# A change to a kernel

A Trainium2 kernel in raw Bass. Each change is traced through the code before it is run; then its result is given, and at the end why.

## The inputs

From the reference program:

~~~python
kernel_name = 'mk_decoder_preln_d1_seqx_r8_06d996'
~~~

The reference program's inputs, by name, type and shape:

~~~text
x: float32 [4, 256, 256]
ctx_1024: float32 [4, 256, 128]
L0_attn_Wq: float32 [256, 256]
L0_attn_Wk: float32 [256, 256]
L0_attn_Wv: float32 [256, 256]
L0_attn_Wo: float32 [256, 256]
L0_xattn_Wq: float32 [128, 128]
L0_xattn_bq: float32 [128]
L0_xattn_Wk: float32 [128, 128]
L0_xattn_bk: float32 [128]
L0_ffn_router_w: float32 [256, 64]
L0_ffn_router_bias: float32 [64]
L0_ffn_wg: float32 [64, 256, 64]
L0_ffn_wu: float32 [64, 256, 64]
L0_ffn_wd: float32 [64, 64, 256]
L0_ffn_swg: float32 [2, 256, 256]
L0_ffn_swu: float32 [2, 256, 256]
L0_ffn_swd: float32 [2, 256, 256]
~~~

## The kernel

This version passes the check below. Parts that the changes do not touch are left out, as marked.

~~~python
from contextlib import ExitStack
import concourse.bass as bass
from concourse import mybir
P = 128
ALU = mybir.AluOpType
ACT = mybir.ActivationFunctionType
F32 = mybir.dt.float32
BF16 = mybir.dt.bfloat16
I32 = mybir.dt.int32
U32 = mybir.dt.uint32
AX = mybir.AxisListType
HEADS = 16
EPS = 1e-5
TOP = 4
MASKED = -1e30
PARTS = 6
MISC_BANKS = 4
GROUP = 8
Y_SLOTS = 4
PT_SLOTS = 8
ROW_SLOTS = TOP
SKIPPED = 8192
def head(k, h):
    stages = [("probs", k, h)]
    if h % 2 == 1:
        stages.append(("causal", k, h // 2))
    if h % 4 == 1 and h > 4:
        stages.append(("pv", k, h // 4 - 1))
    return stages
def stage_order(batches):
    last = batches - 1
    order = [("ln1_stats", 0), ("ln1_apply", 0), ("x_turn", 0), ("qk", 0, 0), ("stack_parts", 0, 0), ("qk", 0, 1), ("stack_parts", 0, 1),
             ("x_weights",)]
# ... lines 34 to 44 left out
        after = {0: [("o_turn", k - 2)], 2: [("wo", k - 2), ("ln2_stats", k - 2)], 5: [("ln2_apply", k - 2)], 6: [("ln2_turn", k - 2)],
                 8: [("xattn", k - 2), ("ln3_stats", k - 2)], 11: [("ln3_apply", k - 2)], 12: [("ln3_turn", k - 2)],
                 14: [("router", k - 2)], 15: [("router_exp", k - 2)]}
# ... lines 48 to 55 left out
        if k >= 1:
            order.append(("pv", k - 1, HEADS // 4 - 1))
    a, b = last - 1, last
    order += [("m_turn", b), ("o_back", a, 0), ("o_back", a, 1), ("ctx_turn", b), ("o_turn", a), ("hot", a - 1), ("ctx_qk", b)]
    after = {0: [("choose", a - 1)], 1: [("wo", a), ("ln2_stats", a)], 3: [("energy", b)], 5: [("energy_exp", b)], 6: [("ln2_apply", a)], 7: [("ln2_turn", a)],
             8: [("att_scale", b)], 10: [("xattn", a), ("ln3_stats", a)], 12: [("att_turn", b)], 15: [("ln3_apply", a)]}
    for h in range(HEADS):
        order += head(b, h) + after.get(h, [])
    order += [("pv", b, HEADS // 4 - 1), ("ln3_turn", a), ("o_back", b, 0), ("o_back", b, 1), ("router", a), ("o_turn", b), ("router_exp", a),
              ("wo", b), ("ln2_stats", b), ("hot", a), ("sh_up", 0), ("ln2_apply", b), ("choose", a), ("ln2_turn", b), ("xattn", b),
              ("ln3_stats", b), ("sh_up", 1), ("ln3_apply", b), ("ln3_turn", b), ("router", b), ("router_exp", b), ("hot", b), ("sh_up", 2),
              ("choose", b),
              ("rank",), ("starts",), ("tiles",), ("positions",)]
    order += [("rows", 0), ("sh_up", 3), ("rows", 1)] + [("sh_down", T) for T in range(4)] + [("rows", 2)]
    for j in range(4):
        order += [("sh_up", 4 + j), ("rows", 3 + j)]
    order += [("rows", 7)] + [("sh_down", T) for T in range(4, 8)]
    return order
IN_MISC = ("x_weights", "x_turn", "qk", "v", "m_turn", "ctx_turn", "ctx_qk", "stack", "energy", "att_turn",
           "o_back", "o_turn", "wo", "ln2_turn", "xattn", "ln3_turn", "router", "pv", "sh_down", "rank", "starts", "tiles")
def decoder_layer(nc, x, ctx, wq, wk, wv, wo, xwq, xbq, xwk, xbk, rw, rb, wg, wu, wd, swg, swu, swd, out):
    B, S, D = x.shape
    C = ctx.shape[2]
    E, _, F = wg.shape
    SH, _, HS = swg.shape
    DK = D // HEADS
    N = B * S
    NT = N // P
    TB = S // P
    DC = D // P
    HC = SH * HS // P
    PAIRS = N * TOP
    MAX_TILES = -(-(PAIRS // P + E) // GROUP) * GROUP
    MIN_LAST = (PAIRS // P - 1) // GROUP
    MAX_LAST = MAX_TILES // GROUP - 1
    ROW = D + 2
    SCALE = float(DK) ** -0.5
    assert TB == 2 and DC == 2 and C == P and HEADS * DK == D and F * 2 == P and D == 2 * P and HC == 4
    ORDER = stage_order(B)
    NORM = {s[0][:3] + str(s[1]): i for i, s in enumerate([s for s in ORDER if s[0].endswith("_stats")])}
    MISC = {s: i for i, s in enumerate([s for s in ORDER if s[0] in IN_MISC])}
    with ExitStack() as stack:
        def sb(name, shape, dt=F32):
            return stack.enter_context(nc.sbuf_tensor("sb_" + name, shape, dt))
        def sem(name):
            return stack.enter_context(nc.semaphore(name))
        def bank(name):
            return stack.enter_context(nc.psum_tensor("ps_" + name, [P, 512], F32))
        score_banks = [bank("s0"), bank("s1")]
        prob_banks = [bank("p0"), bank("p1")]
        misc = [bank(f"m{i}") for i in range(MISC_BANKS)]
        rows_dram = nc.dram_tensor("rows_scratch", (PAIRS + P, ROW), F32, kind="Internal").ap()
        y_dram = nc.dram_tensor("y_scratch", (PAIRS, D), F32, kind="Internal").ap()
        shared_region = sb("attention_or_down", [P, E * D])
        at = [0]
        def part(words):
            at[0] += words
            return shared_region[:, at[0] - words:at[0]]
# ... lines 114 to 132 left out
        chosen = sb("chosen", [P, NT, TOP, E], BF16)
        o_t = sb("o_t", [P, 4, S])
        tok = sb("tok", [P, TB, D])
        feat = sb("feat", [P, DC, S])
# ... lines 137 to 157 left out
        ones_b = sb("ones_b", [P, P], BF16)
        ones = sb("ones", [P, P])
        before = sb("before", [E, E])
# ... lines 161 to 183 left out
        top_f = sb("top_f", [P, TB, 8])
        r_max = sb("r_max", [P, 2])
        r_sum = sb("r_sum", [P, 2])
        top_s = sb("top_s", [P, TB, TOP])
        top_sum = sb("top_sum", [P, 2])
        chose = sb("chose", [P, NT, E], BF16)
        cnt = sb("cnt", [E, 8])
        cnt_i = sb("cnt_i", [E, 1], I32)
        cnt_q = sb("cnt_q", [P, 1], I32)
        wide = o_flat[0:E, 0:3 * P].rearrange("p (r c) -> p r c", r=3)
        in_tile = o_flat[0:E, 384:384 + 2 * MAX_TILES].rearrange("p (r c) -> p r c", r=2)
        tile_f = o_flat[:, 640:640 + 2 * MAX_TILES].rearrange("p (r c) -> p r c", r=2)
        rank_sb = feat[:, :, :].rearrange("p c t -> p (c t)").rearrange("p (t e) -> p t e", t=NT)
        penalty = sb("penalty", [P, MAX_TILES])
        tile_i = sb("tile_i", [P, 2 * MAX_TILES + 1], I32)
        pos_i = sb("pos_i", [P, NT * TOP], I32)
        prod = tok[:, :, :].rearrange("p t (k e) -> p t k e", k=TOP)
        exp_hot = wq_flat[:, 1024:1536].rearrange("p (t k e) -> p t k e", t=TB, k=TOP)
        pos_f = sb("pos_f", [P, NT * TOP])
        row_in = early[:, 0:GROUP * ROW].rearrange("p (s r) -> p s r", s=GROUP)
        y_out = o_flat[:, 0:Y_SLOTS * D].rearrange("p (s n) -> p s n", s=Y_SLOTS)
        xt_in = wq_flat[:, 0:2 * D].rearrange("p (s c t) -> p s c t", s=2, c=DC)
        sil_in = wq_flat[:, 512:640].rearrange("p (s f) -> p s f", s=2)
        h_in = wq_flat[:, 640:768].rearrange("p (s f) -> p s f", s=2)
        ht_in = wq_flat[0:F, 768:1024].rearrange("p (s t) -> p s t", s=2)
# ... lines 209 to 215 left out
        ctx_in = sem("ctx_in")
        misc_full = [sem(f"misc_full{i}") for i in range(MISC_BANKS)]
        misc_free = [sem(f"misc_free{i}") for i in range(MISC_BANKS)]
        (consts, ident_ok, var_ok, rstd_ok, ln1_ok, tok_ok, feat_ok, xt_ok, part1_ok, rest_ok, part2_ok, stk_ok, stk3_ok, stk_used,
         v_ok, stack_ok_d, stack_ok_a, m_part_ok, mt_ok, m_rows, dve, pool, act) = map(sem, (
             "consts", "ident_ok", "var_ok", "rstd_ok", "ln1_ok", "tok_ok", "feat_ok", "xt_ok", "part1_ok", "rest_ok", "part2_ok",
             "stk_ok", "stk3_ok", "stk_used", "v_ok", "stack_ok_d", "stack_ok_a", "m_part_ok", "mt_ok", "m_rows",
             "dve", "pool", "act"))
        (scores_full, scores_used, probs_full, probs_used, causal_ok, pv_done, ot_ok, ctxt_ok, ctxqk_ok, emax_ok, esum_ok, att_ok,
         attt_ok, res_ok, flatt_ok, logits_ok, expd_ok, chose_ok, info_ok) = map(sem, (
             "scores_full", "scores_used", "probs_full", "probs_used", "causal_ok", "pv_done", "ot_ok", "ctxt_ok", "ctxqk_ok",
             "emax_ok", "esum_ok", "att_ok", "attt_ok", "res_ok", "flatt_ok", "logits_ok", "expd_ok", "chose_ok", "info_ok"))
        (up_full, sil_ok, hid_ok, down_done, count_ok, span_ok, tiles_ok, pos_ok, iota_ok, xwt_ok) = map(sem, (
            "up_full", "sil_ok", "hid_ok", "down_done", "count_ok", "span_ok", "tiles_ok", "pos_ok", "iota_ok", "xwt_ok"))
        erec_ok, hot_ok, exp_hot_ok = map(sem, ("erec_ok", "hot_ok", "exp_hot_ok"))
        rows_filled = sem("rows_filled")
        row_sent = [sem(f"row_sent{i}") for i in range(ROW_SLOTS)]
        row_here = [sem(f"row_here{i}") for i in range(GROUP)]
        y_sent = [sem(f"y_sent{i}") for i in range(Y_SLOTS)]
        (turned, xt_here, gu_done, sil_here, h_here, h_turned, ht_here, y_done, y_here, pair_here) = map(sem, (
            "turned", "xt_here", "gu_done", "sil_here", "h_here", "h_turned", "ht_here", "y_done", "y_here", "pair_here"))
        y_loaded = [sem(f"y_loaded{T}") for T in range(NT)]
        sum_ok, stored = sem("sum_ok"), sem("stored")
        def misc_take(eng, s):
            i = MISC[s]
            if i >= MISC_BANKS:
                eng.wait_ge(misc_free[i % MISC_BANKS], i // MISC_BANKS)
            return misc[i % MISC_BANKS]
        def misc_wait(eng, s):
            i = MISC[s]
            eng.wait_ge(misc_full[i % MISC_BANKS], i // MISC_BANKS + 1)
            return misc[i % MISC_BANKS]
        def full(s):
            return misc_full[MISC[s] % MISC_BANKS]
        def free(s):
            return misc_free[MISC[s] % MISC_BANKS]
        def as_bf16(b):
            return b[:, :].bitcast(BF16)
        def key_blocks(blocks, h):
            v = blocks.rearrange("p (a c) -> p a c", a=3)
            return (v[:, 1::-1, :], v[:, 2, :]) if h % 2 == 0 else (v[:, 1:3, :], v[:, 0, :])
        block = stack.enter_context(nc.Block())
        NG = HEADS // 4
        @block.sync
        def _(sp):
# ... lines 261 to 268 left out
            sp.dma_start(x_bias[:, 1:2], xbk.rearrange("(p o) -> p o", o=1)).then_inc(xb_in, 16)
            sp.dma_start(w_o[:, :, :], wo.rearrange("(c p) n -> p c n", p=P)).then_inc(wo_in, 16)
            sp.dma_start(r_w[:, :, :], rw.rearrange("(c p) n -> p c n", p=P)).then_inc(r_in, 16)
            sp.dma_start(r_bias[:, :], rb.rearrange("(o e) -> o e", o=1).broadcast_to([P, E])).then_inc(r_in, 16)
# ... lines 273 to 277 left out
            def load_experts(n):
                nonlocal loads
                for e0, i, w in late[loads:loads + n]:
                    sp.dma_start(gate_up[:, e0:e0 + 8, i, :], w[e0:e0 + 8].rearrange("e (p c) f -> p e (c f)", p=P)).then_inc(gu_in, 16)
                loads += n
# ... lines 283 to 297 left out
            for i in range(ROW_SLOTS):
                sp.wait_ge(row_sent[i], 16 * NT * TOP // ROW_SLOTS)
            sp.wait_ge(tail_in, 16)
            sp.wait_ge(tiles_ok, 1)
            sp.wait_ge(down_done, NT)
            last = nc.sync.value_load(tile_i[0:1, 2 * MAX_TILES:2 * MAX_TILES + 1], min_val=MIN_LAST, max_val=MAX_LAST)
            groups = last + 1
            def load_rows(j, i):
                first = nc.sync.value_load(tile_i[0:1, bass.ds(i + MAX_TILES, 1)], min_val=0, max_val=PAIRS)
                if not isinstance(i, int):
                    sp.wait_ge(turned, i - GROUP + 1)
                    sp.wait_ge(pair_here, i - GROUP + 1)
                sp.dma_start(row_in[:, j, :], rows_dram[bass.ds(first, P), :]).then_inc(row_here[j], 16)
# ... lines 311 to 320 left out
            for T in range(NT):
                sp.wait_ge(sum_ok, T + 1)
                b, t = divmod(T, TB)
                sp.dma_start(out[b, t * P:(t + 1) * P, :], xres[:, T, :]).then_inc(stored, 16)
            sp.wait_ge(stored, 16 * NT)
        @block.tensor
        def _(pe):
            def turn(dst, src, idm, s, last):
                ins = pe.transpose(dst, src, idm)
                if last:
                    ins.then_inc(full(s), 1)
            def turn_feat(s, src):
                b = misc_take(pe, s)
                for c in range(DC):
                    for t in range(TB):
                        turn(b[:, (c * TB + t) * P:(c * TB + t + 1) * P], src[:, t, c * P:(c + 1) * P], ident[:, :], s,
                             c == DC - 1 and t == TB - 1)
            pe.wait_ge(ident_ok, 1)
            for s in ORDER:
# ... lines 340 to 348 left out
                elif stage == "qk":
# ... lines 350 to 354 left out
                    for c in range(DC):
                        ins = pe.matmul(b[:, :], x_t[:, c, t * P:(t + 1) * P], w_qkv[:, c, 0:2 * D], start=c == 0, stop=c == DC - 1)
                    ins.then_inc(full(s), 1)
                elif stage == "v":
                    b = misc_take(pe, s)
                    for t in range(TB):
                        for c in range(DC):
                            ins = pe.matmul(b[:, t * D:(t + 1) * D], x_t[:, c, t * P:(t + 1) * P], w_qkv[:, c, 2 * D:3 * D],
                                            start=c == 0, stop=c == DC - 1)
                    ins.then_inc(full(s), 1)
                elif stage == "stack":
                    k, t, xx, half = a
# ... lines 367 to 371 left out
                    for i in range(8):
                        ins = pe.transpose(b[0:PARTS * DK, i * P:(i + 1) * P],
                                           stk[t][:, xx, half * 8 + i, :, :].rearrange("p r d -> p (r d)"), ident_b[:, :])
                    ins.then_inc(full(s), 1)
                elif stage == "scores":
                    k, h = a
# ... lines 378 to 384 left out
                    R = PARTS * DK
                    pe.matmul(b[:, 0:2 * P], sq[0:R, 0, h, P:2 * P], sq[0:R, 1, h, :], start=True, stop=False, skip_group_check=True)
                    pe.matmul(b[:, 2 * P:3 * P], sq[0:R, 0, h, 0:P], sq[0:R, 1, h, 0:P], start=False, stop=False, skip_group_check=True)
                    pe.matmul(b[:, P:3 * P], ident_b[:, :], mask_b[:, :, :].rearrange("p a b -> p (a b)"),
                              start=False, stop=True, skip_group_check=True).then_inc(scores_full, 1)
                elif stage == "m_turn":
                    k, = a
# ... lines 392 to 395 left out
                elif stage == "probs":
# ... lines 397 to 403 left out
                    R = PARTS * DK + 3
                    first, second = key_blocks(b[:, 0:3 * P], h)
                    pe.matmul(first, sq[0:R, 1, h, 0:P], sq[0:R, 0, h, :], start=True, stop=True, skip_group_check=True)
                    pe.matmul(second, sq[0:R, 1, h, P:2 * P], sq[0:R, 0, h, P:2 * P], start=False, stop=True,
                              skip_group_check=True).then_inc(probs_full, 1)
                elif stage == "pv":
                    k, g = a
# ... lines 411 to 418 left out
                    for j in range(4):
                        h = 4 * g + j
                        ins = pe.matmul(b[32 * j:32 * j + 32, P:2 * P], v_ones[k % 2][:, 1, h, :], key_blocks(pt[:, h % PT_SLOTS, :], h)[1],
                                        start=False, stop=True, skip_group_check=True)
                    ins.then_inc(full(s), 1)
                elif stage == "o_back":
                    k, t = a
# ... lines 426 to 433 left out
                elif stage == "wo":
# ... lines 435 to 439 left out
                    for t in range(TB):
                        for c in range(DC):
                            ins = pe.matmul(b[:, t * D:(t + 1) * D], feat[:, c, t * P:(t + 1) * P], w_o[:, c, :], start=c == 0, stop=c == DC - 1)
                    ins.then_inc(full(s), 1)
                elif stage == "ln2_turn":
                    pe.wait_ge(tok_ok, 2 * a[0] + 2)
# ... lines 446 to 452 left out
                elif stage == "ctx_qk":
                    k, = a
                    pe.wait_ge(ctxt_ok, k + 1)
                    if k == 0:
                        pe.wait_ge(xwt_ok, 1)
                    b = misc_take(pe, s)
                    for i in range(2):
                        ins = pe.matmul(b[:, i * S:(i + 1) * S], x_wt[:, i, :], ctx_t, start=True, stop=True)
                    ins.then_inc(full(s), 1)
                elif stage == "energy":
                    k, = a
                    pe.wait_ge(ctxqk_ok, k + 1)
                    b = misc_take(pe, s)
                    for t in range(TB):
                        ins = pe.matmul(b[:, t * S:(t + 1) * S], ctx_qk[:, 0, t * P:(t + 1) * P], ctx_qk[:, 1, :], start=True, stop=True)
                    ins.then_inc(full(s), 1)
                elif stage == "att_turn":
                    pe.wait_ge(att_ok, a[0] + 1)
                    turn_feat(s, att)
                elif stage == "xattn":
# ... lines 473 to 476 left out
                    for t in range(TB):
                        for c in range(DC):
                            ins = pe.matmul(b[:, t * S:(t + 1) * S], feat[:, c, t * P:(t + 1) * P], att_t[:, k % 2, c, :],
                                            start=c == 0, stop=c == DC - 1)
                    ins.then_inc(full(s), 1)
                elif stage == "ln3_turn":
                    pe.wait_ge(ln1_ok, B + a[0] + 1)
                    turn_feat(s, flat[:, a[0] * TB:(a[0] + 1) * TB, :])
                elif stage == "router":
# ... lines 486 to 490 left out
                    for t in range(TB):
                        T = k * TB + t
                        for c in range(DC):
                            ins = pe.matmul(b[:, t * E:(t + 1) * E], flat_t[:, c, T * P:(T + 1) * P], r_w[:, c, :], start=c == 0, stop=c == DC - 1)
                    ins.then_inc(full(s), 1)
                elif stage == "sh_up":
                    i, = a
# ... lines 498 to 504 left out
                    if i >= 2:
                        pe.wait_ge(hid_ok, i - 1)
                    bg, bu = (score_banks, prob_banks)[i % 2]
                    for b, w in ((bg, sh_g), (bu, sh_u)):
                        for c in range(DC):
                            ins = pe.matmul(b[:, :], w[:, c, j * P:(j + 1) * P], flat_t[:, c, tokens * 512:(tokens + 1) * 512],
                                            start=c == 0, stop=c == DC - 1)
                    ins.then_inc(up_full, 1)
                elif stage == "sh_down":
                    T, = a
                    if T == 0:
                        pe.wait_ge(shd_in, 16 * SH)
                    pe.wait_ge(hid_ok, HC * (T // 4 + 1))
                    b = misc_take(pe, s)
                    for j in range(HC):
                        ins = pe.matmul(b[:, 0:D], hid[:, j, (T % 4) * P:(T % 4 + 1) * P], sh_d[:, j, :], start=j == 0, stop=j == HC - 1)
                    ins.then_inc(full(s), 1)
                elif stage == "rank":
                    pe.wait_ge(chose_ok, B)
                    b = misc_take(pe, s)
                    for T in range(NT):
                        pe.matmul(b[:, T * E:(T + 1) * E], before_b[:, :], chose[:, T, :], start=T == 0, stop=False, skip_group_check=True)
                        for T2 in range(T):
                            ins = pe.matmul(b[:, T * E:(T + 1) * E], ones_b[:, :], chose[:, T2, :], start=False, stop=T2 == NT - 2,
                                            skip_group_check=True)
                    ins.then_inc(full(s), 1)
                elif stage == "starts":
                    b = misc_take(pe, s)
                    for T in range(NT):
                        ins = pe.matmul(b[0:E, 0:1], chose[:, T, :], ones_b[:, 0:1], start=T == 0, stop=T == NT - 1)
                    ins.then_inc(count_ok, 1)
                    pe.wait_ge(span_ok, 1)
                    pe.matmul(b[0:E, 0:1], upto[:, :], cnt[:, 1:2], start=True, stop=True)
                    pe.matmul(b[0:E, 1:2], before[:, :], cnt[:, 0:1], start=True, stop=True)
                    pe.matmul(b[:, 64:64 + E], wide[:, 0, :], before[:, :], start=True, stop=True).then_inc(full(s), 1)
                elif stage == "tiles":
                    pe.wait_ge(span_ok, 2)
                    b = misc_take(pe, s)
                    M = MAX_TILES
                    pe.matmul(b[:, 0:M], ones[0:E, :], in_tile[:, 0, :], start=True, stop=True)
                    pe.matmul(b[:, M:2 * M], wide[:, 1, :], in_tile[:, 1, :], start=True, stop=True)
                    pe.matmul(b[:, 2 * M:3 * M], wide[:, 2, :], in_tile[:, 1, :], start=True, stop=True)
                    pe.matmul(b[:, 3 * M:3 * M + 1], ones[0:E, :], cnt[:, 1:2], start=True, stop=True).then_inc(full(s), 1)
            pe.wait_ge(tiles_ok, 1)
            for i in range(MISC_BANKS):
                pe.wait_ge(misc_free[i], len([u for u in MISC.values() if u % MISC_BANKS == i]))
            pe.wait_ge(hid_ok, 2 * HC)
            pe.wait_ge(gu_in, 16 * 2 * (E // 8))
            pe.wait_ge(dw_in, 16 * (E // 16))
# ... lines 554 to 557 left out
            def read_expert(j, i):
                nc.tensor.reg_load(expert[j], tile_i[0:1, bass.ds(i, 1)])
            def expert_of(j):
                return nc.tensor.snap(expert[j], min_val=0, max_val=E - 1)
            def turn_rows(q, j, i):
                pe.wait_ge(row_here[j], q * 16 + 16)
                rows = row_in[:, j, 0:D].rearrange("p (m c) -> p c m", c=DC)
                pe.transpose(xt_b[j % 2][:, 0:P], rows[:, 0, :], ident[:, :])
                pe.transpose(xt_b[j % 2][:, P:2 * P], rows[:, 1, :], ident[:, :]).then_inc(turned, 1)
            def gate_and_up(j, i):
                e = expert_of(j)
                pe.wait_ge(xt_here, i + 1)
                b = gu_b[j % 2]
                for c in range(DC):
                    ins = pe.matmul(b[:, 0:2 * F], xt_in[:, j % 2, c, :], gate_up[:, bass.ds(e, 1), :, c * F:(c + 1) * F],
                                    start=c == 0, stop=c == DC - 1)
                ins.then_inc(gu_done, 1)
            def turn_h(j, i):
                here = i + 1 if isinstance(i, int) else nc.tensor.to_reg(i + 1)
                pe.wait_ge(tiles_ok, 1)
                pe.wait_ge(h_here, here)
                pe.transpose(ht_b[j % 2][0:F, 0:P], h_in[:, j % 2, :], ident[:, :]).then_inc(h_turned, 1)
            def down(j, i):
                e = expert_of(j)
                pe.wait_ge(ht_here, i + 1)
                if not isinstance(i, int) or i >= 2:
                    pe.wait_ge(y_here, i - 1)
                pe.matmul(y_b[j % 2][:, 0:D], ht_in[:, j % 2, :], down_w[:, bass.ds(e, 1), :], start=True, stop=True).then_inc(y_done, 1)
            for j in range(GROUP):
                read_expert(j, j)
# ... lines 588 to 610 left out
        def _(eng):
            A = nc.scalar
            def load_context(b_):
                eng.dma_start(ctx_sb, ctx[b_].rearrange("(t p) c -> p t c", p=P)).then_inc(ctx_in, 16)
            load_context(0)
            for s in ORDER:
# ... lines 617 to 626 left out
                if stage == "x_weights":
                    b = misc_wait(eng, s)
                    A.copy(x_wt[:, :, :], b[:, 0:2 * C].rearrange("p (x c) -> p x c", x=2)).then_inc(xwt_ok, 1)
                    eng.wait_ge(xwt_ok, 1)
                    eng.sem_inc(free(s), 1)
                elif stage == "x_turn":
# ... lines 633 to 682 left out
                elif stage == "pv":
# ... lines 684 to 686 left out
                    if g == 0 and k >= 1:
                        misc_wait(eng, ("o_back", k - 1, 1))
                    A.copy(o_t[:, g, :], b[:, 0:S]).then_inc(ot_ok, 1)
                    eng.wait_ge(ot_ok, NG * k + g + 1)
                    eng.sem_inc(free(s), 1)
                elif stage in ("o_turn", "ln2_turn"):
# ... lines 693 to 695 left out
                    if n >= 2:
                        misc_wait(eng, ("wo", k) if stage == "ln2_turn" else ("xattn", k - 1))
                    A.copy(feat[:, :, :], b[:, :].rearrange("p (c t) -> p c t", c=DC)).then_inc(feat_ok, 1)
                    eng.wait_ge(feat_ok, n)
                    eng.sem_inc(free(s), 1)
# ... lines 701 to 739 left out
                elif stage == "att_turn":
                    k, = a
                    b = misc_wait(eng, s)
                    if k >= 2:
                        misc_wait(eng, ("xattn", k - 2))
                    A.copy(att_t[:, k % 2, :, :], b[:, :].rearrange("p (c m) -> p c m", c=DC)).then_inc(attt_ok, 1)
                    eng.wait_ge(attt_ok, k + 1)
# ... lines 747 to 761 left out
                elif stage == "sh_up":
# ... lines 763 to 766 left out
                    b = (score_banks, prob_banks)[i % 2][0]
                    A.activation(sil[:, i % 2, :], b[:, :], ACT.Silu).then_inc(sil_ok, 1)
                elif stage == "rows":
                    T, = a
                    if T == 0:
                        eng.wait_ge(info_ok, B)
                        misc_wait(eng, ("xattn", B - 1))
                    for slot in range(TOP):
                        if T >= 1:
                            eng.wait_ge(row_sent[slot], 16 * T)
                        A.copy(row_out[:, slot, 0:D], flat[:, T, :])
                        A.copy(row_out[:, slot, D:ROW], pair_info[:, T * TOP + slot, :]).then_inc(rows_filled, 1)
            eng.wait_ge(tiles_ok, 1)
            last = nc.scalar.value_load(tile_i[0:1, 2 * MAX_TILES:2 * MAX_TILES + 1], min_val=MIN_LAST, max_val=MAX_LAST)
            groups = last + 1
            gu_b, y_b = prob_banks, misc[2:4]
            SENT = 16 * GROUP // Y_SLOTS
            def silu(j, i):
                eng.wait_ge(gu_done, i + 1)
                if not isinstance(i, int) or i >= 2:
                    eng.wait_ge(h_here, i - 1)
                A.activation(sil_in[:, j % 2, :], gu_b[j % 2][:, 0:F], ACT.Silu).then_inc(sil_here, 1)
            def weigh(q, j, i):
                eng.wait_ge(y_done, i + 1)
                if not isinstance(i, int) or i >= Y_SLOTS:
                    eng.wait_ge(y_sent[j % Y_SLOTS], q * SENT + j // Y_SLOTS * 16)
                A.activation(y_out[:, j % Y_SLOTS, :], y_b[j % 2][:, 0:D], ACT.Copy, scale=pair_w[:, j:j + 1]).then_inc(y_here, 1)
# ... lines 794 to 810 left out
        def _(eng):
            V = nc.vector
            steps = [0]
            def then(ins):
                steps[0] += 1
                ins.then_inc(dve, 1)
                eng.wait_ge(dve, steps[0])
            def stats(kind, k):
                for t in range(TB):
                    ins = V.bn_stats(bn[:, kind, t, :], xres[:, k * TB + t, :])
                then(ins)
                for t in range(TB):
                    ins = V.bn_aggr(mv[:, kind, t, :], bn[:, kind, t, :])
                then(ins)
                V.tensor_scalar(shift[:, kind, :], mv[:, kind, :, 0], -1.0, None, ALU.mult)
                V.tensor_scalar(mv[:, kind, :, 1], mv[:, kind, :, 1], EPS, None, ALU.add).then_inc(var_ok, 1)
            for s in ORDER:
                stage, a = s[0], s[1:]
# ... lines 829 to 851 left out
                    def three(v):
                        return v.unsqueeze(2).to_broadcast([P, HEADS, 3, DK])
                    def two(v):
                        return v.unsqueeze(2).to_broadcast([P, HEADS, 2, DK])
# ... lines 856 to 889 left out
                elif stage == "o_back":
# ... lines 891 to 893 left out
                    if t == 0 and k >= 1:
                        misc_wait(eng, ("ln2_turn", k - 1))
                    then(V.reciprocal(o_rec[:, :], heads[:, :, DK]))
                    ins = V.tensor_tensor(tok[:, t, :].rearrange("p (h d) -> p h d", h=HEADS), heads[:, :, 0:DK],
# ... lines 898 to 908 left out
                elif stage == "energy":
                    k, = a
                    b = misc_wait(eng, s)
                    then(V.reduce_max(e_max[:, 0:2], b[:, :].rearrange("p (t n) -> p t n", t=TB), AX.X))
                    V.tensor_scalar(e_max[:, 2:4], e_max[:, 0:2], -1.0, None, ALU.mult).then_inc(emax_ok, 1)
                elif stage == "att_scale":
                    k, = a
                    eng.wait_ge(esum_ok, k + 1)
                    V.reciprocal(e_sum[:, 2:4], e_sum[:, 0:2]).then_inc(erec_ok, 1)
                elif stage == "router":
# ... lines 919 to 924 left out
                    then(V.reduce_max(r_max[:, :], logits[:, :, :], AX.X))
                    V.tensor_scalar(r_max[:, :], r_max[:, :], -1.0, None, ALU.mult).then_inc(logits_ok, 1)
                    then(V.tensor_tensor(biased[:, :, :], logits[:, :, :], r_bias[:, :].unsqueeze(1).to_broadcast([P, TB, E]), ALU.add))
                    for t in range(TB):
# ... lines 929 to 934 left out
                elif stage == "hot":
                    k, = a
                    T0 = k * TB
                    eng.wait_ge(iota_ok, 1)
                    for t in range(TB):
                        ins = V.tensor_tensor(chosen[:, T0 + t, :, :], iota_e[:, :].unsqueeze(1).to_broadcast([P, TOP, E]),
# ... lines 941 to 959 left out
                elif stage == "sh_up":
                    i, = a
                    tokens, j = divmod(i, HC)
                    eng.wait_ge(sil_ok, i + 1)
                    if i == HC:
                        misc_wait(eng, ("sh_down", 3))
                    b = (score_banks, prob_banks)[i % 2][1]
                    V.tensor_tensor(hid[:, j, :], b[:, :], sil[:, i % 2, :], ALU.mult).then_inc(hid_ok, 1)
                elif stage == "sh_down":
                    T, = a
                    b = misc_wait(eng, s)
                    then(V.tensor_tensor(xres[:, T, :], b[:, 0:D], xres[:, T, :], ALU.add))
                    eng.sem_inc(free(s), 1)
                    eng.sem_inc(down_done, 1)
                elif stage == "rank":
                    b = misc_wait(eng, s)
                    then(V.tensor_copy(rank_sb[:, :, :], b[:, :].rearrange("p (t e) -> p t e", t=NT)))
                    eng.sem_inc(free(s), 1)
                elif stage == "starts":
                    bi = MISC[s] % MISC_BANKS
                    b = misc[bi]
                    eng.wait_ge(count_ok, 1)
                    then(V.tensor_copy(cnt[:, 0:1], b[0:E, 0:1]))
                    then(V.tensor_scalar(cnt_i[:, :], cnt[:, 0:1], float(P - 1), None, ALU.add))
                    then(V.tensor_scalar(cnt_i[:, :], cnt_i[:, :], P.bit_length() - 1, None, ALU.arith_shift_right))
                    V.tensor_copy(cnt[:, 1:2], cnt_i[:, :])
                    then(V.tensor_scalar(wide[:, 0, :], ones[0:E, :], cnt[:, 0:1], None, ALU.mult))
                    eng.sem_inc(span_ok, 1)
                    misc_wait(eng, s)
                    then(V.tensor_copy(cnt[:, 2:4], b[0:E, 0:2]))
                    then(V.tensor_tensor(rank_sb[:, :, :], rank_sb[:, :, :],
                                         b[:, 64:64 + E].unsqueeze(1).to_broadcast([P, NT, E]), ALU.add))
                    eng.sem_inc(free(s), 1)
                    then(V.tensor_tensor(cnt[:, 4:5], cnt[:, 2:3], cnt[:, 1:2], ALU.subtract))
                    then(V.tensor_scalar(cnt[:, 5:6], cnt[:, 4:5], float(P), None, ALU.mult))
                    V.tensor_tensor(cnt[:, 6:7], cnt[:, 3:4], cnt[:, 5:6], ALU.subtract)
                    then(V.tensor_tensor(cnt[:, 7:8], cnt[:, 0:1], cnt[:, 5:6], ALU.add))
                    for i in range(2):
                        V.tensor_scalar(wide[:, 1 + i, :], ones[0:E, :], cnt[:, 6 + i:7 + i], None, ALU.mult)
                    V.tensor_scalar(in_tile[:, 0, :], iota_t[0:E, :], cnt[:, 2:3], None, ALU.is_ge)
                    then(V.tensor_scalar(in_tile[:, 1, :], iota_t[0:E, :], cnt[:, 4:5], None, ALU.is_ge))
                    then(V.tensor_tensor(in_tile[:, 1, :], in_tile[:, 1, :], in_tile[:, 0, :], ALU.subtract))
                    eng.sem_inc(span_ok, 1)
                elif stage == "tiles":
                    M = MAX_TILES
                    b = misc_wait(eng, s)
                    V.tensor_scalar(tile_i[:, 0:M], b[:, 0:M], float(E - 1), None, ALU.min)
                    V.scalar_tensor_tensor(out=tile_f[:, 0, :], in0=iota_t[:, :], scalar=float(P), in1=b[:, M:2 * M], op0=ALU.mult, op1=ALU.add)
                    V.scalar_tensor_tensor(out=tile_f[:, 1, :], in0=iota_t[:, :], scalar=-float(P), in1=b[:, 2 * M:3 * M], op0=ALU.mult, op1=ALU.add)
                    then(V.tensor_scalar(cnt_q[:, :], b[:, 3 * M:3 * M + 1], -1.0, None, ALU.add))
                    eng.sem_inc(free(s), 1)
                    V.tensor_scalar(tile_i[:, 2 * M:2 * M + 1], cnt_q[:, :], GROUP.bit_length() - 1, None, ALU.arith_shift_right)
                    V.tensor_scalar(tile_i[:, M:2 * M], tile_f[:, 0, :], float(PAIRS), None, ALU.min)
                    then(V.tensor_scalar(penalty[:, :], tile_f[:, 1, :], iota_p[:, 0:1], float(SKIPPED), ALU.is_le, ALU.mult))
                    eng.sem_inc(tiles_ok, 1)
                elif stage == "positions":
                    for T in range(NT):
                        buf = prod[:, T % 2]
                        if T >= 2:
                            eng.wait_ge(dve, steps[0])
                        then(V.tensor_tensor(buf, chosen[:, T, :, :], rank_sb[:, T, :].unsqueeze(1).to_broadcast([P, TOP, E]), ALU.mult))
                        ins = V.reduce_sum(pos_f[:, T * TOP:(T + 1) * TOP], buf, AX.X)
                        if T == NT - 1:
                            then(ins)
                    V.tensor_copy(pos_i[:, :], pos_f[:, :]).then_inc(pos_ok, 1)
            xt_b, gu_b, ht_b = score_banks, prob_banks, misc[0:2]
            last = nc.vector.value_load(tile_i[0:1, 2 * MAX_TILES:2 * MAX_TILES + 1], min_val=MIN_LAST, max_val=MAX_LAST)
            groups = last + 1
            def take_rows(q, j, i):
                eng.wait_ge(row_here[j], q * 16 + 16)
                if not isinstance(i, int):
                    eng.wait_ge(y_sent[j % Y_SLOTS], q * (16 * GROUP // Y_SLOTS) + 16 * (j // Y_SLOTS - 1))
                V.tensor_copy(pair_w[:, j:j + 1], row_in[:, j, D + 1:D + 2])
                V.tensor_tensor(pair_i[:, j:j + 1], row_in[:, j, D:D + 1], penalty[:, bass.ds(i, 1)], ALU.add).then_inc(pair_here, 1)
            def keep_turned(j, i):
                eng.wait_ge(turned, i + 1)
                V.tensor_copy(xt_in[:, j % 2, :, :], xt_b[j % 2][:, 0:2 * P].rearrange("p (c t) -> p c t", c=DC)).then_inc(xt_here, 1)
            def hidden(j, i):
                eng.wait_ge(sil_here, i + 1)
                V.tensor_tensor(h_in[:, j % 2, :], gu_b[j % 2][:, F:2 * F], sil_in[:, j % 2, :], ALU.mult).then_inc(h_here, 1)
            def keep_h(j, i):
                eng.wait_ge(h_turned, i + 1)
                if not isinstance(i, int) or i >= 2:
                    eng.wait_ge(y_done, i - 1)
                V.tensor_copy(ht_in[:, j % 2, :], ht_b[j % 2][0:F, 0:P]).then_inc(ht_here, 1)
# ... lines 1045 to 1062 left out
            for T in range(NT):
                eng.wait_ge(y_loaded[T], 16)
                then(V.tensor_tensor(y_back[:, T, 0:2, :], y_back[:, T, 0:2, :], y_back[:, T, 2:4, :], ALU.add))
                then(V.tensor_tensor(y_back[:, T, 0, :], y_back[:, T, 0, :], y_back[:, T, 1, :], ALU.add))
                V.tensor_tensor(xres[:, T, :], xres[:, T, :], y_back[:, T, 0, :], ALU.add).then_inc(sum_ok, 1)
        @block.gpsimd
        def _(eng):
            G = nc.gpsimd
            steps = [0]
            def then(ins):
                steps[0] += 1
                ins.then_inc(pool, 1)
                eng.wait_ge(pool, steps[0])
            G.memset(neg_half[:, :], -0.5)
            then(G.memset(ident[:, :], 0.0))
# ... lines 1078 to 1098 left out
            def iotas():
                G.iota(iota_e[:, :], pattern=[[1, E]], base=0, channel_multiplier=0, allow_small_or_imprecise_dtypes=True)
                G.iota(iota_t[:, :], pattern=[[1, MAX_TILES]], base=0, channel_multiplier=0, allow_small_or_imprecise_dtypes=True)
                G.iota(iota_p[:, :], pattern=[[0, 1]], base=0, channel_multiplier=1, allow_small_or_imprecise_dtypes=True)
                then(G.iota(pair_info[:, :, 0].rearrange("p (t k) -> p t k", t=NT), pattern=[[P * TOP, NT], [1, TOP]], base=0,
                            channel_multiplier=TOP, allow_small_or_imprecise_dtypes=True))
                eng.sem_inc(iota_ok, 1)
            norm = 0
            for s in ORDER:
                stage, a = s[0], s[1:]
                if stage in ("ln1_stats", "ln2_stats", "ln3_stats"):
# ... lines 1110 to 1112 left out
                    then(G.tensor_tensor(rstd[:, kind, :], mv[:, kind, :, 1], neg_half[:, :], ALU.pow))
                    G.tensor_tensor(shift[:, kind, :], shift[:, kind, :], rstd[:, kind, :], ALU.mult).then_inc(rstd_ok, 1)
                    if norm == 1:
                        constants()
# ... lines 1117 to 1133 left out
                    eng.wait_ge(expd_ok, k + 1)
                    eng.wait_ge(hot_ok, k + 1)
                    for t in range(TB):
                        ins = G.tensor_tensor(exp_hot[:, t], chosen[:, T0 + t, :, :], expd[:, t, :].unsqueeze(1).to_broadcast([P, TOP, E]), ALU.mult)
                    ins.then_inc(exp_hot_ok, 1)
                elif stage == "causal":
                    k, i = a
                    eng.wait_ge(probs_used, k * HEADS + 2 * i + 2)
                    lo = (2 * i) % PT_SLOTS
                    v = pt[:, lo:lo + 2, :].rearrange("p s c -> p (s c)")[:, P:5 * P].rearrange("p (a c) -> p a c", a=4)
                    G.affine_select(out=v, in_=v, pattern=[[0, 4], [1, P]], compare_op=ALU.is_ge, fill=0.0, base=0,
                                    channel_multiplier=-1).then_inc(causal_ok, 1)
            eng.wait_ge(pos_ok, 1)
            for n in range(NT * TOP):
                slot = n % ROW_SLOTS
                eng.wait_ge(rows_filled, n + 1)
                G.indirect_dma_start(rows_dram, bass.IndirectOffsetOnAxis(pos_i[:, n:n + 1], 0), row_out[:, slot, :], None) \
                    .then_inc(row_sent[slot], 16)
            last = nc.gpsimd.value_load(tile_i[0:1, 2 * MAX_TILES:2 * MAX_TILES + 1], min_val=MIN_LAST, max_val=MAX_LAST)
            groups = last + 1
            bound = nc.gpsimd.to_reg(PAIRS - 1)
            def send(j, i):
                here = i + 1 if isinstance(i, int) else nc.gpsimd.to_reg(i + 1)
                eng.wait_ge(pos_ok, 1)
                eng.wait_ge(y_here, here)
                G.indirect_dma_start(y_dram, bass.IndirectOffsetOnAxis(pair_i[:, j:j + 1], 0), y_out[:, j % Y_SLOTS, :], None,
                                     bounds_check=bound, oob_is_err=False).then_inc(y_sent[j % Y_SLOTS], 16)
            for j in range(GROUP):
                send(j, j)
            with eng.Fori(1, groups) as q:
                for j in range(GROUP):
                    send(j, q * GROUP + j)
_INS = ['x', 'ctx_1024', 'L0_attn_Wq', 'L0_attn_Wk', 'L0_attn_Wv', 'L0_attn_Wo', 'L0_xattn_Wq', 'L0_xattn_bq', 'L0_xattn_Wk',
        'L0_xattn_bk', 'L0_ffn_router_w', 'L0_ffn_router_bias', 'L0_ffn_wg', 'L0_ffn_wu', 'L0_ffn_wd', 'L0_ffn_swg', 'L0_ffn_swu',
        'L0_ffn_swd']
def kernel(**inputs):
# ... lines 1170 to 1174 left out
    for name in _INS:
        a = np.ascontiguousarray(inputs[name])
        arrays[f"in_{name}"] = a
        args.append(nc.dram_tensor(f"in_{name}", a.shape, mybir.dt.from_np(a.dtype), kind="ExternalInput").ap())
    args.append(nc.dram_tensor("out_0", arrays["in_x"].shape, F32, kind="ExternalOutput").ap())
# ... lines 1180 to 1183 left out
~~~

## The check

Each version is built for the chip and then run in the instruction-level simulator with its race detector on. The run must end, and the outputs must be finite and agree with the reference within bounds. A version can fail by a data race, a semaphore race, a deadlock, NaN or inf, wrong values, a read of memory that it has not written, or a refusal by the build. The simulator fills memory that was never written with NaN and refuses most reads of bytes that still belong to an earlier tile.

## Change 1, to the kernel above

~~~diff
--- before.py
+++ after.py
@@ -65,14 +65,14 @@
               ("wo", b), ("ln2_stats", b), ("hot", a), ("sh_up", 0), ("ln2_apply", b), ("choose", a), ("ln2_turn", b), ("xattn", b),
               ("ln3_stats", b), ("sh_up", 1), ("ln3_apply", b), ("ln3_turn", b), ("router", b), ("router_exp", b), ("hot", b), ("sh_up", 2),
               ("choose", b),
-              ("rank",), ("starts",), ("tiles",), ("positions",)]
-    order += [("rows", 0), ("sh_up", 3), ("rows", 1)] + [("sh_down", T) for T in range(4)] + [("rows", 2)]
-    for j in range(4):
-        order += [("sh_up", 4 + j), ("rows", 3 + j)]
-    order += [("rows", 7)] + [("sh_down", T) for T in range(4, 8)]
+              ("rank",), ("counts",), ("starts",)]
+    order += [("positions", 0), ("rows", 0), ("positions", 1), ("sh_up", 3), ("rows", 1), ("positions", 2), ("positions", 3),
+              ("sh_down", 0), ("sh_down", 1), ("positions", 4), ("positions", 5), ("sh_down", 2), ("sh_down", 3), ("rows", 2),
+              ("positions", 6), ("positions", 7), ("sh_up", 4), ("spans",), ("rows", 3), ("sh_up", 5), ("tiles",), ("rows", 4),
+              ("sh_up", 6), ("rows", 5), ("sh_up", 7), ("rows", 6)] + [("sh_down", T) for T in range(4, 8)] + [("rows", 7)]
     return order
 IN_MISC = ("x_weights", "x_turn", "qk", "v", "m_turn", "ctx_turn", "ctx_qk", "stack", "energy", "att_turn",
-           "o_back", "o_turn", "wo", "ln2_turn", "xattn", "ln3_turn", "router", "pv", "sh_down", "rank", "starts", "tiles")
+           "o_back", "o_turn", "wo", "ln2_turn", "xattn", "ln3_turn", "router", "pv", "sh_down", "rank", "counts", "spans", "tiles")
 def decoder_layer(nc, x, ctx, wq, wk, wv, wo, xwq, xbq, xwk, xbk, rw, rb, wg, wu, wd, swg, swu, swd, out):
     B, S, D = x.shape
     C = ctx.shape[2]
@@ -193,7 +193,6 @@
         wide = o_flat[0:E, 0:3 * P].rearrange("p (r c) -> p r c", r=3)
         in_tile = o_flat[0:E, 384:384 + 2 * MAX_TILES].rearrange("p (r c) -> p r c", r=2)
         tile_f = o_flat[:, 640:640 + 2 * MAX_TILES].rearrange("p (r c) -> p r c", r=2)
-        rank_sb = feat[:, :, :].rearrange("p c t -> p (c t)").rearrange("p (t e) -> p t e", t=NT)
         penalty = sb("penalty", [P, MAX_TILES])
         tile_i = sb("tile_i", [P, 2 * MAX_TILES + 1], I32)
         pos_i = sb("pos_i", [P, NT * TOP], I32)
@@ -225,8 +224,8 @@
          attt_ok, res_ok, flatt_ok, logits_ok, expd_ok, chose_ok, info_ok) = map(sem, (
              "scores_full", "scores_used", "probs_full", "probs_used", "causal_ok", "pv_done", "ot_ok", "ctxt_ok", "ctxqk_ok",
              "emax_ok", "esum_ok", "att_ok", "attt_ok", "res_ok", "flatt_ok", "logits_ok", "expd_ok", "chose_ok", "info_ok"))
-        (up_full, sil_ok, hid_ok, down_done, count_ok, span_ok, tiles_ok, pos_ok, iota_ok, xwt_ok) = map(sem, (
-            "up_full", "sil_ok", "hid_ok", "down_done", "count_ok", "span_ok", "tiles_ok", "pos_ok", "iota_ok", "xwt_ok"))
+        (up_full, sil_ok, hid_ok, down_done, span_ok, tiles_ok, pos_ok, iota_ok, xwt_ok) = map(sem, (
+            "up_full", "sil_ok", "hid_ok", "down_done", "span_ok", "tiles_ok", "pos_ok", "iota_ok", "xwt_ok"))
         erec_ok, hot_ok, exp_hot_ok = map(sem, ("erec_ok", "hot_ok", "exp_hot_ok"))
         rows_filled = sem("rows_filled")
         row_sent = [sem(f"row_sent{i}") for i in range(ROW_SLOTS)]
@@ -525,20 +524,24 @@
                     for T in range(NT):
                         pe.matmul(b[:, T * E:(T + 1) * E], before_b[:, :], chose[:, T, :], start=T == 0, stop=False, skip_group_check=True)
                         for T2 in range(T):
-                            ins = pe.matmul(b[:, T * E:(T + 1) * E], ones_b[:, :], chose[:, T2, :], start=False, stop=T2 == NT - 2,
-                                            skip_group_check=True)
+                            pe.matmul(b[:, T * E:(T + 1) * E], ones_b[:, :], chose[:, T2, :], start=False, stop=False, skip_group_check=True)
+                elif stage == "counts":
+                    b = misc_take(pe, s)
+                    for T in range(NT):
+                        ins = pe.matmul(b[0:E, 0:1], chose[:, T, :], ones_b[:, 0:1], start=T == 0, stop=T == NT - 1)
                     ins.then_inc(full(s), 1)
                 elif stage == "starts":
-                    b = misc_take(pe, s)
-                    for T in range(NT):
-                        ins = pe.matmul(b[0:E, 0:1], chose[:, T, :], ones_b[:, 0:1], start=T == 0, stop=T == NT - 1)
-                    ins.then_inc(count_ok, 1)
                     pe.wait_ge(span_ok, 1)
+                    b = misc[MISC[("rank",)] % MISC_BANKS]
+                    pe.matmul(b[:, :], wide[:, 0, :], before[:, :].unsqueeze(1).to_broadcast([E, NT, E]), start=False, stop=True,
+                              skip_group_check=True).then_inc(full(("rank",)), 1)
+                elif stage == "spans":
+                    pe.wait_ge(span_ok, 2)
+                    b = misc_take(pe, s)
                     pe.matmul(b[0:E, 0:1], upto[:, :], cnt[:, 1:2], start=True, stop=True)
-                    pe.matmul(b[0:E, 1:2], before[:, :], cnt[:, 0:1], start=True, stop=True)
-                    pe.matmul(b[:, 64:64 + E], wide[:, 0, :], before[:, :], start=True, stop=True).then_inc(full(s), 1)
+                    pe.matmul(b[0:E, 1:2], before[:, :], cnt[:, 0:1], start=True, stop=True).then_inc(full(s), 1)
                 elif stage == "tiles":
-                    pe.wait_ge(span_ok, 2)
+                    pe.wait_ge(span_ok, 3)
                     b = misc_take(pe, s)
                     M = MAX_TILES
                     pe.matmul(b[:, 0:M], ones[0:E, :], in_tile[:, 0, :], start=True, stop=True)
@@ -971,24 +974,19 @@
                     then(V.tensor_tensor(xres[:, T, :], b[:, 0:D], xres[:, T, :], ALU.add))
                     eng.sem_inc(free(s), 1)
                     eng.sem_inc(down_done, 1)
-                elif stage == "rank":
-                    b = misc_wait(eng, s)
-                    then(V.tensor_copy(rank_sb[:, :, :], b[:, :].rearrange("p (t e) -> p t e", t=NT)))
-                    eng.sem_inc(free(s), 1)
-                elif stage == "starts":
-                    bi = MISC[s] % MISC_BANKS
-                    b = misc[bi]
-                    eng.wait_ge(count_ok, 1)
+                elif stage == "counts":
+                    b = misc_wait(eng, s)
                     then(V.tensor_copy(cnt[:, 0:1], b[0:E, 0:1]))
+                    eng.sem_inc(free(s), 1)
+                    then(V.tensor_scalar(wide[:, 0, :], ones[0:E, :], cnt[:, 0:1], None, ALU.mult))
+                    eng.sem_inc(span_ok, 1)
                     then(V.tensor_scalar(cnt_i[:, :], cnt[:, 0:1], float(P - 1), None, ALU.add))
                     then(V.tensor_scalar(cnt_i[:, :], cnt_i[:, :], P.bit_length() - 1, None, ALU.arith_shift_right))
-                    V.tensor_copy(cnt[:, 1:2], cnt_i[:, :])
-                    then(V.tensor_scalar(wide[:, 0, :], ones[0:E, :], cnt[:, 0:1], None, ALU.mult))
+                    then(V.tensor_copy(cnt[:, 1:2], cnt_i[:, :]))
                     eng.sem_inc(span_ok, 1)
-                    misc_wait(eng, s)
+                elif stage == "spans":
+                    b = misc_wait(eng, s)
                     then(V.tensor_copy(cnt[:, 2:4], b[0:E, 0:2]))
-                    then(V.tensor_tensor(rank_sb[:, :, :], rank_sb[:, :, :],
-                                         b[:, 64:64 + E].unsqueeze(1).to_broadcast([P, NT, E]), ALU.add))
                     eng.sem_inc(free(s), 1)
                     then(V.tensor_tensor(cnt[:, 4:5], cnt[:, 2:3], cnt[:, 1:2], ALU.subtract))
                     then(V.tensor_scalar(cnt[:, 5:6], cnt[:, 4:5], float(P), None, ALU.mult))
@@ -1013,15 +1011,14 @@
                     then(V.tensor_scalar(penalty[:, :], tile_f[:, 1, :], iota_p[:, 0:1], float(SKIPPED), ALU.is_le, ALU.mult))
                     eng.sem_inc(tiles_ok, 1)
                 elif stage == "positions":
-                    for T in range(NT):
-                        buf = prod[:, T % 2]
-                        if T >= 2:
-                            eng.wait_ge(dve, steps[0])
-                        then(V.tensor_tensor(buf, chosen[:, T, :, :], rank_sb[:, T, :].unsqueeze(1).to_broadcast([P, TOP, E]), ALU.mult))
-                        ins = V.reduce_sum(pos_f[:, T * TOP:(T + 1) * TOP], buf, AX.X)
-                        if T == NT - 1:
-                            then(ins)
-                    V.tensor_copy(pos_i[:, :], pos_f[:, :]).then_inc(pos_ok, 1)
+                    T, = a
+                    rank_b = misc_wait(eng, ("rank",))
+                    buf = prod[:, T % 2]
+                    then(V.tensor_tensor(buf, chosen[:, T, :, :], rank_b[:, T * E:(T + 1) * E].unsqueeze(1).to_broadcast([P, TOP, E]), ALU.mult))
+                    if T == NT - 1:
+                        eng.sem_inc(free(("rank",)), 1)
+                    then(V.reduce_sum(pos_f[:, T * TOP:(T + 1) * TOP], buf, AX.X))
+                    V.tensor_copy(pos_i[:, T * TOP:(T + 1) * TOP], pos_f[:, T * TOP:(T + 1) * TOP]).then_inc(pos_ok, 1)
             xt_b, gu_b, ht_b = score_banks, prob_banks, misc[0:2]
             last = nc.vector.value_load(tile_i[0:1, 2 * MAX_TILES:2 * MAX_TILES + 1], min_val=MIN_LAST, max_val=MAX_LAST)
             groups = last + 1
@@ -1143,9 +1140,10 @@
                     v = pt[:, lo:lo + 2, :].rearrange("p s c -> p (s c)")[:, P:5 * P].rearrange("p (a c) -> p a c", a=4)
                     G.affine_select(out=v, in_=v, pattern=[[0, 4], [1, P]], compare_op=ALU.is_ge, fill=0.0, base=0,
                                     channel_multiplier=-1).then_inc(causal_ok, 1)
-            eng.wait_ge(pos_ok, 1)
             for n in range(NT * TOP):
                 slot = n % ROW_SLOTS
+                if slot == 0:
+                    eng.wait_ge(pos_ok, n // TOP + 1)
                 eng.wait_ge(rows_filled, n + 1)
                 G.indirect_dma_start(rows_dram, bass.IndirectOffsetOnAxis(pos_i[:, n:n + 1], 0), row_out[:, slot, :], None) \
                     .then_inc(row_sent[slot], 16)
~~~

### Trace

1. The hunks in order.
 - `stage_order`: `rank, counts, starts`, then eight `("positions", T)` spread among `rows`, `sh_up` and `sh_down`, with `spans` and `tiles` moved late.
 - `IN_MISC`: `starts` leaves; `counts` and `spans` enter. All later `MISC` indices, and so their banks, shift.
 - `rank_sb` (a view of `feat`) is gone.
 - Semaphore `count_ok` is gone.
 - PE: `rank` no longer signals. `counts` takes its own bank. `starts` accumulates into the rank bank and signals `full(("rank",))`. `spans` is new. `tiles` waits `span_ok` 3.
 - Vector: the `rank` copy and its free are gone. `counts` and `spans` split the old block. `positions` T reads the rank bank, and only T = NT-1 frees it.
 - Pool: `pos_ok` is waited per group of four rows.

2. Shapes. `rank` fills `b[:, :]` seen as `(t e)` with t=NT over 512 words, so NT*E = 512. `sh_down` runs T = 0..7, and the final waits use NT, so NT = 8 and E = 64. Eight position stages appear, 0 to 7, so T = 7 is the freeing one.

3. Accumulation in the rank bank. T=0 issues `start=True` on columns 0..63, which clears the bits of the whole 2 KiB bank. Columns from 64 on are then overwritten by their first matmul and added to by the rest. `starts` uses `start=False` over all 512 columns, where every bit is set, so it adds the expert starts. Could `counts` in between clear bits? It takes the next `MISC` index, hence another bank, and the zero region described in the Trainium skill's PSUM page is one bank. The sum is right.

4. Operands of `starts`. `wide[:, 0, :]` is [64,128] fp32 and `before` broadcast is [64,8,64] fp32, 512 moving columns: one bank and within the moving limit. Who writes `wide[:, 0, :]`? Vector `counts` does, with `then(...)` before `eng.sem_inc(span_ok, 1)`, and PE waits `span_ok` 1. The order holds.

5. `span_ok` values: 1 after `wide`, 2 after `cnt[:, 1:2]`, 3 at the end of `spans`. PE waits 1, 2 and 3 in that order, and all increments come from Vector. PE `spans` reads `cnt[:, 0:1]` and `cnt[:, 1:2]`, both completed by value 2. This closes.

6. `positions` data. Does Vector read the rank bank while PE writes it? `misc_wait(eng, ("rank",))` needs the increment on the `starts` matmul, the last PE write there; the PSUM page asks for the increment on the producing matmul, which is the case. `buf` alternates over `prod[:, 0]` and `prod[:, 1]`, each reduction goes through `then`, and `pos_i` is copied before `pos_ok` rises. `prod` aliases `tok`, whose PE readers (`ln2_turn` of the last batch) precede `rank` on PE, and matmuls complete in program order. There is one PSUM input per instruction. Pool's wait is `n // TOP + 1` at slot 0: n=0 waits 1, n=4 waits 2, n=28 waits 8. Each matches the group of `pos_i` columns it reads.

7. Bank reuse in the new order. Let r = `MISC[("rank",)]`. Walking `ORDER` after it, with `starts`, `positions`, `rows` and `sh_up` outside `IN_MISC`:
 - `rank` = r, `counts` = r+1
 - `sh_down` 0 = r+2, `sh_down` 1 = r+3
 - `sh_down` 2 = r+4, `sh_down` 3 = r+5
 - `spans` = r+6, `tiles` = r+7
 - `sh_down` 4..7 = r+8..r+11
With `MISC_BANKS = 4`, `sh_down` 2 lands in bank r % 4, the rank bank.

8. What does PE wait for at `sh_down` 2? `misc_take` runs `eng.wait_ge(misc_free[i % MISC_BANKS], i // MISC_BANKS)` with i = r+4, so the value is r//4 + 1. The bank's earlier uses up to and including `rank` number r//4 + 1, each freed once. The closing PE wait, a `len([...])` per bank, agrees with one free per use. So rank's own free is required.

9. Where is rank's free? The old `elif stage == "rank"` block that did `eng.sem_inc(free(s), 1)` right after its copy is deleted. The only one left is `if T == NT - 1: eng.sem_inc(free(("rank",)), 1)`, in `positions` 7. Vector's order is:
 - positions 0, 1, (sh_up 3), positions 2, 3
 - sh_down 0, sh_down 1
 - positions 4, 5
 - sh_down 2, sh_down 3
 - positions 6, 7.
Positions 7 lies behind `sh_down` 2 on Vector.

10. Can Vector get past `sh_down` 2? It runs `b = misc_wait(eng, s)`, which waits `misc_full[r % 4]` for (r+4)//4 + 1 = r//4 + 2. The rank use, signalled by `starts`, brings that semaphore to r//4 + 1. The next increment belongs to PE's `sh_down` 2 matmul, which has not issued because PE is held in `misc_take`. PE waits for Vector's free, and Vector waits for PE's matmul. Each engine has one in-order stream, so neither can skip ahead.

11. Could another engine supply either increment? In the printed code ScalarE has no `sh_down`, `rank` or `positions` branch among its frees, and Pool only sends rows. Any later use of bank r % 4 sits behind `sh_down` 2 on PE. Nothing breaks the cycle. It does not depend on r or on timing.

12. Is the point reached? `sh_down` 0 and 1 use banks r+2 and r+3 mod 4, last used by stages before `rank` and freed as those were. `hid_ok` 4 is met after `sh_up` 3, which both engines pass earlier. `counts` frees its own bank, so r+5 would be free. Before that point `rows` 1 on ScalarE needs `row_sent` 16, which Pool gives once `pos_ok` is 1. Execution reaches the stuck pair without another stall.

13. Lines left out from `stage_order` lie before the changed tail, so they change only r. The `constants` and `kernel` lines have no bearing on the bank cycle.

14. Weighing. The accumulation, `span_ok` and `pos_ok` protocols and the `prod` reuse hold. The one fault is certain on every schedule: the rank bank is held until `positions` 7, while `sh_down` 2, earlier in both PE's and Vector's order, needs that same bank. The forecast is a deadlock, with PE at `misc_free` and Vector at `misc_full` of bank r % 4.

Verdict before the run: it deadlocks (chance of passing: 2 in 100).

### Result

The version deadlocked.

~~~text
DeadlockException: Deadlock detected!
simulate(): machine quiescent with 22 timeline(s) still parked — deadlock:
  Core 0: DVE waits for PE, PE waits for DVE.
  The program has branches, so an instruction said to be still to come may never run.
  Core 0: DVE is stuck at I-4306 (TensorTensor, kernel.py:974): misc_full1 (Sem116) is 30 and must be >= 31. PE I-1893 (Matmult, kernel.py:519) would add 1, but comes 3 instructions after I-1890, where PE is stuck; 1 more instruction would add to it.
  Core 0: PE is stuck at I-1890 (Matmult, kernel.py:519): misc_free1 (Sem120) is 29 and must be >= 30. DVE I-4308 (EventSemaphore, just before kernel.py:974) would add 1, but comes 1 instruction after I-4306, where DVE is stuck; 2 more instructions would add to it.
  Core 0: SP is stuck at I-104 (EventSemaphore, just before kernel.py:302): row_sent0 (Sem178) is 48 and must be >= 128. PL I-4954 (DMACopy, kernel.py:1148) would add 16, but comes 1 instruction after I-4953, where PL is stuck; 4 more instructions would add to it.
  Core 0: ACT is stuck a
~~~

## Trying a fix

Steps 7 to 10 found this fault: PE I-1890 at misc_free1 29 of 30 is `sh_down` 2 awaiting rank's free, and DVE I-4306 at misc_full1 30 of 31 awaits that matmul. `positions` 6 and 7 must precede `sh_down` 2.

~~~diff
--- before.py
+++ after.py
@@ -68,6 +68,6 @@
               ("rank",), ("counts",), ("starts",)]
     order += [("positions", 0), ("rows", 0), ("positions", 1), ("sh_up", 3), ("rows", 1), ("positions", 2), ("positions", 3),
-              ("sh_down", 0), ("sh_down", 1), ("positions", 4), ("positions", 5), ("sh_down", 2), ("sh_down", 3), ("rows", 2),
-              ("positions", 6), ("positions", 7), ("sh_up", 4), ("spans",), ("rows", 3), ("sh_up", 5), ("tiles",), ("rows", 4),
+              ("sh_down", 0), ("sh_down", 1), ("positions", 4), ("positions", 5), ("positions", 6), ("positions", 7),
+              ("sh_down", 2), ("sh_down", 3), ("rows", 2), ("sh_up", 4), ("spans",), ("rows", 3), ("sh_up", 5), ("tiles",), ("rows", 4),
               ("sh_up", 6), ("rows", 5), ("sh_up", 7), ("rows", 6)] + [("sh_down", T) for T in range(4, 8)] + [("rows", 7)]
     return order
~~~

`positions` 7 now frees the rank bank before Vector waits for `sh_down` 2, and it needs only `full(("rank",))`, which PE signals in `starts`. Bank indices stay as they were, because `positions` is outside `IN_MISC`. `spans` and `tiles` then reuse banks freed by `sh_down` 0 and 1. The remaining risk is a fault in the tail that the deadlock hid, perhaps in left-out lines; the printed waits there all appear to close. Chance of passing: 88 in 100.

The patched version failed with a data race.

~~~text
RaceCondition: Single-core race (core 0)
READ(sb_tile_i) without proper synchronization with prior op WRITE(sb_tile_i) which is DVE instruction #390, but this READ is only synchronized with DVE instructions through #385.
Prior Instruction I-4359 : DVE TensorScalarPtr out=[dt.int32@sb_tile_i_set+192:[[193, 128], [1, 1]]] in=[dt.int32@sb_cnt_q_set:[[1, 128], [1, 1]], 3] op0=AluOpType.arith_shift_right reverse0=False op1=AluOpType.bypass reverse1=False apply_transpose=False is_tensor_scalar_addr=False is_scalar_tensor_tensor=False is_tensor_tensor_scan=False negate_second_output=False 
Current Instruction I-5036 :  PL TensorLoad out=[R[Pool_tmp_load_sb_tile_i_5035]] in=[dt.int32@sb_tile_i_set+192:[[193, 1], [1, 1]]] 
~~~

### A second try, on top of the first

The first fault is gone: the run passes the deadlock, and a race that it hid now shows. The message says that Pool's I-5036, the `nc.gpsimd.value_load` of `tile_i`, is ordered only through DVE #385, while I-4359, the write of column 192, is #390. Pool's last waits before that load are `pos_ok` and `rows_filled`. In the original, `positions` followed `tiles` on Vector, so `pos_ok` also covered `tile_i`. Change 1 moved ("tiles",) behind every `positions`, so `pos_ok` 8 now rises first, and `rows_filled` comes from ScalarE. A repair must order the load after `tiles`. `tiles_ok` rises after its last `then`, and SP, PE and ScalarE already wait for it before their loads; Vector reads its own writes behind the wait in that `then`. Only Pool lacks the wait.

~~~diff
--- before.py
+++ after.py
@@ -1148,4 +1148,5 @@
                 G.indirect_dma_start(rows_dram, bass.IndirectOffsetOnAxis(pos_i[:, n:n + 1], 0), row_out[:, slot, :], None) \
                     .then_inc(row_sent[slot], 16)
+            eng.wait_ge(tiles_ok, 1)
             last = nc.gpsimd.value_load(tile_i[0:1, 2 * MAX_TILES:2 * MAX_TILES + 1], min_val=MIN_LAST, max_val=MAX_LAST)
             groups = last + 1
~~~

Vector raises `tiles_ok` once, after the wait in the `then` of `penalty`, which follows the write of column 192. Pool has issued all row scatters by then, so its new wait holds back nothing that `tiles` needs, and no new cycle arises. The remaining risk is another reader in left-out lines that relied on `pos_ok` implying `tiles`; the later printed `send` calls also wait for `y_here`, which follows the expert work. Chance of passing: 88 in 100.

The patched version passed the check.

The run confirms both hunks together, not on a chip. The order hunk alone passed the deadlock; the Pool wait was not run alone. They cure both faults: the rank bank is free before `sh_down` 2, and the load follows `tiles`. The patch gives up placing `sh_down` 2 and 3 before `positions` 6 and 7. The first try looked only at whether the printed waits close, and so missed one that was absent: Pool's load had no wait for `tiles`.

## Why change 1 failed

A bank's next taker waits for every earlier free, by `misc_take`; that free must not sit behind a wait on the taker. Before the change `rank` was freed directly after its copy to `rank_sb`.

A load of what another engine wrote needs a wait that can end only after that write; formerly `positions` came after `tiles`, so Pool's wait for `pos_ok` served both.

A chip would hang too (not run): the Trainium skill's page on debugging hangs names unsatisfiable semaphore waits as a cause.

The trace in hindsight. The forecast was right. Steps 7 to 10 decided it.

Step 14 is false in "`pos_ok` protocols ... hold" and "The one fault". Step 6 tested `pos_ok` only for the `pos_i` columns, not for the later `value_load` that the same wait used to cover. The first try's run showed that second fault, and the patched version closes it.

Steps 11 and 12 partly rest on left-out ScalarE and PE lines; the result settles that both engines of the cycle reach the pair.

To carry over. When a bank's release moves to a later stage, number the ring again and check that the releasing engine reaches the release without waiting, directly or through another engine, for the stage that takes that bank next. When a semaphore's increment moves earlier, recheck each read that its wait used to cover.
